# A change to a kernel

A Trainium2 kernel in Tile for eight cores. Each change is traced through the code before it is run; then its result is given, and at the end why.

## The inputs

From the reference program:

~~~python
kernel_name = 'mk_adj_resnorm_d1_adj_r2_368dfd'
_drawn_inputs = setup_float32
def setup_float32(seed: int=0):
    np.random.seed(seed)
    _w = jnp.asarray
    def _rec_inputs():
        import jax
        import jax.numpy as jnp
        _gk = jax.random.key(0)
        x = -0.0005963 + 1.001 * jax.random.normal(jax.random.fold_in(_gk, 1), (2048, 256), jnp.float32)
        _a = jax.random.bernoulli(jax.random.fold_in(_gk, 2), 0.0078125, (2048, 2048))
        _a = jnp.logical_or(_a, jnp.swapaxes(_a, -1, -2))
        _a = jnp.logical_or(_a, jnp.eye(2048, dtype=bool))
        _af = _a.astype(jnp.float32)
        adj = _af
        return (x, adj)
    x, adj = _rec_inputs()
    def _L0_gnn_setup():
        import jax, jax.numpy as jnp
        import numpy as np
        N = 3072
        D_IN = 256
        D_OUT = 256
        DENSITY = 0.005
        key = jax.random.key(0)
        ks = jax.random.split(key, 12)
        x = jax.random.normal(ks[0], (N, D_IN), dtype=jnp.float32)
        adj_a = (jax.random.uniform(ks[1], (N, N)) < DENSITY).astype(jnp.float32)
        adj_b = (jax.random.uniform(ks[2], (N, N)) < DENSITY).astype(jnp.float32)
        W_sa = jax.random.normal(ks[3], (D_IN, D_OUT), dtype=jnp.float32) * (1.414 / np.sqrt(D_IN + D_OUT))
        a_sa = jax.random.normal(ks[4], (1, 2 * D_OUT), dtype=jnp.float32) * (1.414 / np.sqrt(1 + 2 * D_OUT))
        stdv = 1.0 / np.sqrt(D_OUT)
        W_gcnb = jax.random.uniform(ks[5], (D_IN, D_OUT), minval=-stdv, maxval=stdv, dtype=jnp.float32)
        b_gcnb = jax.random.uniform(ks[6], (D_OUT,), minval=-stdv, maxval=stdv, dtype=jnp.float32)
        s = 1.0 / np.sqrt(2 * D_IN)
        Wa = jax.random.uniform(ks[7], (1, 2 * D_IN), minval=-s, maxval=s, dtype=jnp.float32)
        ba = jax.random.uniform(ks[8], (1,), minval=-s, maxval=s, dtype=jnp.float32)
        Wb = jax.random.uniform(ks[9], (1, 2 * D_IN), minval=-s, maxval=s, dtype=jnp.float32)
        bb = jax.random.uniform(ks[10], (1,), minval=-s, maxval=s, dtype=jnp.float32)
        return {'x': x, 'adj_a': adj_a, 'adj_b': adj_b, 'W_sa': W_sa, 'a_sa': a_sa, 'W_gcnb': W_gcnb, 'b_gcnb': b_gcnb, 'Wa': Wa, 'ba': ba, 'Wb': Wb, 'bb': bb}
    _L0_gnn_all = _L0_gnn_setup()
    _L0_gnn_in = {k: v for k, v in _L0_gnn_all.items() if k in ('W_sa', 'a_sa', 'W_gcnb', 'b_gcnb', 'Wa', 'ba', 'Wb', 'bb')}
    del _L0_gnn_all
    return {'x': x, 'adj': adj, 'L0_gnn_W_sa': _L0_gnn_in['W_sa'], 'L0_gnn_a_sa': _L0_gnn_in['a_sa'], 'L0_gnn_W_gcnb': _L0_gnn_in['W_gcnb'], 'L0_gnn_b_gcnb': _L0_gnn_in['b_gcnb'], 'L0_gnn_Wa': _L0_gnn_in['Wa'], 'L0_gnn_ba': _L0_gnn_in['ba'], 'L0_gnn_Wb': _L0_gnn_in['Wb'], 'L0_gnn_bb': _L0_gnn_in['bb']}
def setup_float32(seed=0):
    import zlib
    import numpy as np
    out = dict(_drawn_inputs(seed))
    spreads = {}
    factors = {'L0_gnn_a_sa': 5.401, 'L0_gnn_b_gcnb': 8.0, 'L0_gnn_Wa': 4.394}
    for name, (base, spread) in spreads.items():
        noise = np.random.default_rng([zlib.crc32(name.encode()), seed]).standard_normal(out[name].shape)
        drawn = base * np.exp(spread * noise) if base else spread * noise
        out[name] = jnp.asarray(drawn.astype(out[name].dtype))
    for name, factor in factors.items():
        out[name] = (out[name] * factor).astype(out[name].dtype)
    return out
def setup_inputs():
    return {k: jnp.asarray(v).astype(jnp.bfloat16) for k, v in setup_float32(0).items()}
~~~

## The kernel

This version passes the check below.

~~~python
import math
import concourse.bass as bass
import concourse.tile as tile
from concourse import mybir
from concourse.libnrt import ArmIdentity
from concourse.masks import make_identity
from concourse.replica_groups import get_dma_mask_from_physical, logical_to_physical_core_id
BF = mybir.dt.bfloat16
F32 = mybir.dt.float32
ACT = mybir.ActivationFunctionType
ALU = mybir.AluOpType
AX = mybir.AxisListType
P = 128
N = 2048
D = 256
R = 256
NT = N // P
NODE = 128
NWARM = 10
def input_shard_spec():
    return {"adj": (("core_a", "core_b", "hbm"), None)}
def kernel(tc, ins, outs):
    nc = tc.nc
    x, adj = ins["x"], ins["adj"]
    W_sa, a_sa = ins["L0_gnn_W_sa"], ins["L0_gnn_a_sa"]
    W_g, b_g = ins["L0_gnn_W_gcnb"], ins["L0_gnn_b_gcnb"]
    Wa, ba, Wb, bb = (ins["L0_gnn_" + k] for k in ("Wa", "ba", "Wb", "bb"))
    out = outs[0]
    PE, V, S, G = nc.tensor, nc.vector, nc.scalar, nc.gpsimd
    def mm(o, l, r, start=False, stop=False):
        PE.matmul(o, lhsT=l, rhs=r, start=start, stop=stop, skip_group_check=True)
    with (
        tc.sbuf_pool(name="sb", bufs=1) as sb,
        tc.psum_pool(name="ps", bufs=1) as ps,
        tc.manual_schedule(),
    ):
        wsa = sb.tile([P, 2, D], BF, name="wsa")
        acol = sb.tile([P, 4], BF, name="acol")
        arow = sb.tile([1, 2 * D], BF, name="arow")
        xown = sb.tile([P, 2, D], BF, name="xown")
        x_sb = sb.tile([P, NT, D], BF, name="x_sb")
        adj_sb = sb.tile([P, 2, N], BF, name="adj_sb")
        wgx = sb.tile([P, 2, D + 2], BF, name="wgx")
        brow = sb.tile([P, 2], BF, name="brow")
        bbc = sb.tile([P, D], BF, name="bbc")
        vb = sb.tile([P, 2, D], F32, name="vb")
        half = sb.tile([P, 1], F32, name="half")
        wab = sb.tile([P, 2, 2], BF, name="wab")
        wxl = sb.tile([P, 2, 2], BF, name="wxl")
        wcol = sb.tile([P, 2, 4], BF, name="wcol")
        slp = sb.tile([P, 2, 2], BF, name="slp")
        ident = sb.tile([P, P], BF, name="ident")
        ones = sb.tile([P, R], BF, name="ones")
        mhalf = sb.tile([P, 2], F32, name="mhalf")
        lneps = sb.tile([P, 1], F32, name="lneps")
        every = [sb.tile([P, 7, D], BF, name=f"every{t}") for t in range(2)]
        mine = [sb.tile([P, D], BF, name=f"mine{t}") for t in range(2)]
        st = sb.tile([P, 2, 9], F32, name="st")
        junk = sb.tile([P, 1], F32, name="junk")
        sro = sb.tile([P, 2], F32, name="sro")
        srg = sb.tile([P, 8, 2], F32, name="srg")
        def load_x(eng, lo, hi):
            eng.dma_start(out=x_sb[:, lo:hi, :], in_=x[P * lo : P * hi, :].rearrange("(t p) d -> p t d", p=P))
        def load_adj(eng, q):
            eng.dma_start(
                out=adj_sb[:, :, 512 * q : 512 * q + 512],
                in_=adj[:, 512 * q : 512 * q + 512].rearrange("(t p) j -> p t j", t=2),
            )
        nc.sync.dma_start(out=wsa[:], in_=W_sa.rearrange("(c p) d -> p c d", p=P))
        load_adj(nc.sync, 0)
        nc.sync.dma_start(out=arow[:], in_=a_sa[:, :])
        pid = S.partition_id()
        S.dma_start(out=xown[:], in_=x[bass.ds(pid * R, R), :].rearrange("(t p) d -> p t d", t=2))
        load_x(nc.sync, 0, 4)
        load_adj(nc.sync, 1)
        load_adj(nc.sync, 2)
        load_x(nc.sync, 4, 8)
        load_x(nc.sync, 8, 12)
        V.memset(ones[:], 1.0)
        V.memset(brow[:], 0.0)
        make_identity(nc, ident[:])
        G.memset(mhalf[:], -0.5)
        G.memset(half[:], 0.5)
        G.memset(lneps[:], math.log(1e-5))
        S.activation(junk[:], lneps[:], ACT.Exp)
        for t in range(2):
            V.memset(every[t][:], 0.0)
        V.memset(st[:, :, 6:8], 0.0)
        V.memset(st[:, :, 8:9], 4e-5 * D)
        pm = ps.tile([P, 512], F32, name="pm")
        psl = ps.tile([P, 512], F32, name="psl")
        pT = ps.tile([P, 2, R], F32, name="pT")
        pP = [ps.tile([P, 512], F32, name=f"pP{c}") for c in range(2)]
        def tr_tile(dt, name):
            return ps.tile([P, 1024 if dt == BF else 512], dt, name=name, tag="tr", bufs=3)
        adjT = sb.tile([P, NT, R], BF, name="adjT")
        e1 = sb.tile([P, NT, R], BF, name="e1")
        dm = sb.tile([P, NT, R], BF, name="dm")
        e2 = sb.tile([P, NT, R], BF, name="e2")
        xd = sb.tile([P, NT, D], BF, name="xd")
        dj = sb.tile([P, NT], F32, name="dj")
        djb = sb.tile([P, NT], BF, name="djb")
        xTo = sb.tile([P, 2, R], BF, name="xTo")
        eps = sb.tile([P, 2], F32, name="eps")
        wsaT = sb.tile([P, 2, D], BF, name="wsaT")
        Tb = sb.tile([P, 2, R], BF, name="Tb")
        gate = sb.tile([P, 2, 4], F32, name="gate")
        v1 = sb.tile([P, 2, D], F32, name="v1")
        Pb = sb.tile([P, 2, R], BF, name="Pb")
        rs = sb.tile([P, 2], F32, name="rs")
        x2 = sb.tile([P, 2, D], BF, name="x2")
        mv = sb.tile([P, 2, 2], F32, name="mv")
        rstd = sb.tile([P, 2], F32, name="rstd")
        z = [sb.tile([P, D], F32, name=f"z{t}") for t in range(2)]
        th = [sb.tile([P, D], BF, name=f"th{t}") for t in range(2)]
        y = [sb.tile([P, D], BF, name=f"y{t}") for t in range(2)]
        pas = {}
        def warm(n):
            for _ in range(n):
                mm(pP[1][:, 0:R], ones[:, 0:P], ones[:], start=True, stop=True)
        def nsr(j):
            return srg[:, j // 2, j % 2 : j % 2 + 1]
        def scaled_x(eng, lo, hi):
            for j in range(lo, hi):
                eng.tensor_scalar(xd[:, j, :], x_sb[:, j, :], dj[:, j : j + 1], 0.0, op0=ALU.mult, op1=ALU.add)
        def adj_transposes(q, lo=0, hi=4, into=None):
            dst = tr_tile(BF, f"pa{q}")[:] if into is None else into
            for u in range(lo, hi):
                pas[4 * q + u] = dst
                j = 4 * q + u
                for t in range(2):
                    PE.transpose(
                        dst[:, u * R + t * P : u * R + t * P + P], adj_sb[:, t, j * P : j * P + P], ident[:]
                    )
        def adj_evac(q, copy, lo=0, hi=4):
            copy(adjT[:, 4 * q + lo : 4 * q + hi, :].rearrange("p t i -> p (t i)"), pas[4 * q + lo][:, R * lo : R * hi])
        def t_mms(q, lo=0, hi=4):
            for j in range(4 * q + lo, 4 * q + hi):
                for c in range(2):
                    mm(pT[:, c, :], x_sb[:, j, c * P : c * P + P], adjT[:, j, :],
                       start=j == 0 and c == 0, stop=j == NT - 1)
        def rowsums(q, t):
            for j in range(4 * q, 4 * q + 4):
                mm(pm[:, t : t + 1], e2[:, j, t * P : t * P + P], djb[:, j : j + 1],
                   start=j == 0 and t == 0, stop=j == NT - 1)
        def p_mms(q, lo=0, hi=R, cs=(0, 1), tiles=range(4)):
            for j in (4 * q + u for u in tiles):
                for c in cs:
                    mm(pP[c][:, lo:hi], xd[:, j, c * P : c * P + P], e2[:, j, lo:hi],
                       start=j == 0, stop=j == NT - 1)
        def exps(q, lo=0, hi=4):
            for j in range(4 * q + lo, 4 * q + hi):
                S.activation(e1[:, j, :], psl[:, 0:R], ACT.Exp, bias=nsr(j))
        def masks(q):
            js = slice(4 * q, 4 * q + 4)
            V.tensor_scalar(dm[:, js, :], adjT[:, js, :], 0.0, None, op0=ALU.not_equal)
        def mins(q, by_half=False, hs=(0, 1)):
            for h in hs:
                if by_half:
                    w = (slice(None), slice(4 * q, 4 * q + 4), slice(P * h, P * h + P))
                else:
                    w = (slice(None), slice(4 * q + 2 * h, 4 * q + 2 * h + 2), slice(None))
                V.tensor_tensor(e2[w], e1[w], dm[w], op=ALU.min)
        with tc.collective(replica_groups=[list(range(8))], shared_outs=[srg[:]], sems=1) as cc:
            for o, src in enumerate((ba, bb)):
                G.dma_start(out=brow[0:1, o : o + 1], in_=src.rearrange("(o d) -> o d", o=1))
            warm(NWARM)
            ptw = tr_tile(BF, "ptw")
            for dc in range(2):
                for kc in range(2):
                    PE.transpose(
                        ptw[:, dc * D + kc * P : dc * D + kc * P + P], wsa[:, kc, dc * P : dc * P + P], ident[:]
                    )
            V.tensor_copy(wsaT[:].rearrange("p a b -> p (a b)"), ptw[:, 0:512])
            adj_transposes(0, 0, 2)
            pac = pm[:, 8:12]
            for c in range(4):
                mm(pac[:, c : c + 1], arow[:, P * c : P * c + P], ones[0:1, 0:1], start=c == 0, stop=True)
            V.tensor_copy(acol[:], pac)
            adj_evac(0, S.copy, 0, 2)
            pxo = [tr_tile(BF, "pxo"), pP[0][:].bitcast(BF)]
            for kc in range(2):
                for t in range(2):
                    PE.transpose(pxo[kc][:, t * P : t * P + P], xown[:, t, kc * P : kc * P + P], ident[:])
            pw = pm[:, 16:20].rearrange("p (k s) -> p k s", k=2)
            for kc in range(2):
                for dc in range(2):
                    mm(pw[:, kc, :], wsaT[:, dc, kc * P : kc * P + P],
                       acol[:].rearrange("p (s c) -> p c s", s=2)[:, dc, :],
                       start=kc == 0 and dc == 0, stop=dc == 1)
            V.tensor_copy(xTo[:, 0, :], pxo[0][:, 0:R])
            V.tensor_scalar(wcol[:, :, 0:2], pw, -0.99, None, op0=ALU.mult)
            V.tensor_copy(xTo[:, 1, :], pxo[1][:, 0:R])
            V.scalar_tensor_tensor(
                wcol[:, :, 2:4], in0=pw, scalar=-0.99, in1=wcol[:, :, 0:2], op0=ALU.mult, op1=ALU.subtract
            )
            adj_transposes(0, 2, 4, into=tr_tile(BF, "pa0b")[:])
            adj_evac(0, S.copy, 2, 4)
            t_mms(0, 0, 1)
            psc = pm[:, 32:36].rearrange("p (t s) -> p t s", t=2)
            for t in range(2):
                for k, (kc, v) in enumerate(((0, 0), (1, 0), (0, 2), (1, 2))):
                    mm(psc[:, t, :], xTo[:, kc, t * P : t * P + P], wcol[:, kc, v : v + 2],
                       start=t == 0 and k == 0, stop=k == 3)
            V.tensor_copy(sro[:], psc[:, :, 1])
            V.memset(adj_sb[:, 0, 1536:1537], 0.0)
            t_mms(0, 1, 2)
            inc = cc.remote_dma_broadcast_einops(srg[:], sro[:], remote_sem=cc.sems[0], repeat="R p f -> S p R f")
            load_adj(nc.sync, 3)
            load_x(nc.sync, 12, 16)
            nc.sync.dma_start(out=wgx[:, :, 0:D], in_=W_g.rearrange("(c p) d -> p c d", p=P))
            nc.sync.dma_start(out=bbc[:], in_=b_g.rearrange("(o d) -> o d", o=1).to_broadcast([P, D]))
            with nc.allow_non_contiguous_dma(reason="small columns"):
                for g, w in enumerate((Wa, Wb)):
                    cols = w.rearrange("o (c p) -> p (o c)", p=P)
                    nc.sync.dma_start(out=wab[:, :, g], in_=cols[:, 0:2])
                    nc.sync.dma_start(out=wxl[:, :, g], in_=cols[:, 2:4])
            cc.wait_inc(cc.sems[0], inc, acquire=[srg[:]])
        with tc.collective(replica_groups=[list(range(8))], shared_outs=[every[0][:], every[1][:]], sems=4) as cc:
            V.tensor_copy(slp[:, :, 0], psc[:, :, 0])
            V.tensor_tensor(slp[:, :, 1], psc[:, :, 0], slp[:, :, 0], op=ALU.subtract)
            S.activation(eps[:], psc[:, :, 0], ACT.Exp, bias=lneps[:], scale=-0.01 / 0.99)
            adj_transposes(1)
            adj_evac(1, V.tensor_copy)
            for t in range(2):
                for v in range(2):
                    mm(psl[:, t * P : t * P + P], slp[:, t, v : v + 1].to_broadcast([P, P]), ident[:],
                       start=t == 0 and v == 0, stop=v == 1)
            adj_transposes(2)
            t_mms(0, 2, 4)
            S.activation(dj[:], srg[:].rearrange("p a b -> p (a b)"), ACT.Exp, scale=0.01 / 0.99)
            G.tensor_copy(djb[:], dj[:])
            scaled_x(G, 0, 14)
            G.tensor_copy(wgx[:, :, D : D + 2], wab[:])
            exps(0)
            adj_evac(2, V.tensor_copy)
            masks(0)
            masks(1)
            t_mms(1)
            mins(0)
            exps(1)
            masks(2)
            t_mms(2)
            adj_transposes(3)
            mins(1, hs=(0,))
            adj_evac(3, V.tensor_copy)
            mins(1, hs=(1,))
            exps(2)
            p_mms(0)
            for t in range(2):
                rowsums(0, t)
            masks(3)
            t_mms(3)
            mins(2)
            scaled_x(V, 14, 16)
            p_mms(1)
            for t in range(2):
                rowsums(1, t)
            exps(3, 0, 2)
            exps(3, 2, 4)
            S.copy(Tb[:], pT[:])
            V.tensor_scalar(x2[:], xown[:], 2.0, None, op0=ALU.mult)
            mins(3, by_half=True)
            pv = [tr_tile(F32, f"pv{t}") for t in range(2)]
            def value_mms(t):
                ts = slice(t * P, t * P + P)
                mm(pv[t][:, D : D + 2], ones[:, 0:P], brow[:], start=True)
                for c in range(2):
                    mm(pv[t][:, D : D + 2], xTo[:, c, ts], wxl[:, c, :])
                for c in range(2):
                    mm(pv[t][:, 0 : D + 2], Tb[:, c, ts], wgx[:, c, :], stop=c == 1)
            def gates(t):
                S.activation(gate[:, t, 0:2], pv[t][:, D : D + 2], ACT.Tanh, scale=0.5)
            def value_bias(t):
                V.tensor_tensor(vb[:, t, :], pv[t][:, 0:D], bbc[:], op=ALU.add)
            def value_gate(t):
                S.activation(gate[:, t, 0:2], gate[:, t, 0:2], ACT.Identity, bias=half[:], scale=0.5)
            def value_scale(t):
                S.activation(v1[:, t, :], vb[:, t, :], ACT.Copy, scale=gate[:, t, 1:2])
            rowsums(2, 0)
            p_mms(2, 0, P)
            value_mms(0)
            gates(0)
            rowsums(3, 0)
            p_mms(3, 0, P)
            value_mms(1)
            pu = [tr_tile(F32, "pu0"), pT[:].rearrange("p a b -> p (a b)")]
            def evac_p(t, c, eng):
                ts = slice(t * P, t * P + P)
                eng(Pb[:, c, ts], pP[c][:, ts])
            def rs_add(t):
                V.tensor_add(rs[:, t : t + 1], pm[:, t : t + 1], eps[:, t : t + 1])
            def rs_inv(t):
                V.reciprocal(rs[:, t : t + 1], rs[:, t : t + 1])
            def rs_gate(t):
                V.tensor_mul(rs[:, t : t + 1], rs[:, t : t + 1], gate[:, t, 0:1])
            def u_mms(t):
                for c in range(2):
                    mm(pu[t][:, 0:D], Pb[:, c, t * P : t * P + P], wsa[:, c, :], start=c == 0, stop=c == 1)
            def gated(t):
                V.scalar_tensor_tensor(
                    z[t][:], in0=pu[t][:, 0:D], scalar=rs[:, t : t + 1], in1=v1[:, t, :], op0=ALU.mult, op1=ALU.add
                )
                S.activation(th[t][:], z[t][:], ACT.Tanh, scale=0.5)
            def norm_y(t):
                V.tensor_tensor(y[t][:], th[t][:], x2[:, t, :], op=ALU.add)
            def norm_rstd(t):
                V.bn_aggr(mv[:, t, :], st[:, t, :])
                if t == 0:
                    G.tensor_tensor(rstd[:, 0:1], mv[:, 0, 1:2], mhalf[:, 0:1], op=ALU.pow)
                else:
                    S.activation(rstd[:, 1:2], mv[:, 1, 1:2], ACT.Abs_reciprocal_sqrt)
            def norm_out(t):
                V.tensor_scalar(
                    mine[t][:], y[t][:], mv[:, t, 0:1], rstd[:, t : t + 1], op0=ALU.subtract, op1=ALU.mult
                )
            def send(t):
                for arm in tc.SwitchCoreId([mybir.EngineType.Pool], n=NODE):
                    rank = arm.logical % 8
                    base = arm.logical - rank
                    if rank == 0:
                        if t == 0:
                            cc.wait_entry_barrier(synchronizes=[every[0][:], every[1][:]])
                        incs = 0
                        for r in range(1, 8):
                            m = get_dma_mask_from_physical(logical_to_physical_core_id(base + r), arm.pa.phys)
                            incs += m.bit_count()
                        cc.wait_inc(cc.sems[t], incs, acquire=[every[t][:]])
                    else:
                        dst = ArmIdentity(logical_to_physical_core_id(base), n=NODE)
                        m = get_dma_mask_from_physical(arm.pa.phys, dst.pa.phys)
                        cc.remote_dma(
                            every[t][:, rank - 1, :], mine[t][:], remote_sem=cc.sems[t], local_sem=cc.sems[2 + t],
                            pid=dst.pa.pnc, routing_id=dst.pa.rid, dma_engine_mask=m,
                        )
            def sends_done():
                for arm in tc.SwitchCoreId([mybir.EngineType.Pool], n=NODE):
                    rank = arm.logical % 8
                    if rank:
                        dst = logical_to_physical_core_id(arm.logical - rank)
                        m = get_dma_mask_from_physical(arm.pa.phys, dst)
                        for t in range(2):
                            cc.wait_inc(cc.sems[2 + t], m.bit_count(), acquire_for_writing=[mine[t][:]])
            value_gate(0)
            rs_add(0)
            value_bias(0)
            rs_inv(0)
            evac_p(0, 0, V.tensor_copy)
            evac_p(0, 1, S.copy)
            rs_gate(0)
            value_scale(0)
            rowsums(2, 1)
            rowsums(3, 1)
            u_mms(0)
            value_bias(1)
            gates(1)
            value_gate(1)
            p_mms(2, P, R)
            gated(0)
            value_scale(1)
            rs_add(1)
            p_mms(3, P, R, cs=(0,))
            p_mms(3, P, R, cs=(1,))
            rs_inv(1)
            evac_p(1, 0, V.tensor_copy)
            norm_y(0)
            evac_p(1, 1, S.copy)
            rs_gate(1)
            u_mms(1)
            V.bn_stats(st[:, 0, 0:6], y[0][:])
            norm_rstd(0)
            gated(1)
            norm_out(0)
            norm_y(1)
            send(0)
            V.bn_stats(st[:, 1, 0:6], y[1][:])
            norm_rstd(1)
            norm_out(1)
            send(1)
            sent = G.memset(junk[:], 0.0)
            sends_done()
        oview = out.rearrange("(r t p) d -> t p r d", t=2, p=P)
        for t in range(2):
            nc.sync.dma_start(out=oview[t, :, 0, :], in_=mine[t][:])
        stores = [nc.sync.dma_start(out=oview[t, :, 1:8, :], in_=every[t][:]) for t in range(2)]
        tc.add_manual_dep(stores[0].ins, sent.ins.name,
            mybir.DependencyInfo(mybir.DependencyClass.Sync, mybir.DependencyReason.DATA), reason="sends first")
~~~

## The check

Each version is built for the chip and then run in the instruction-level simulator with its race detector on. The run must end, and the outputs must be finite and agree with the reference within bounds. A version can fail by a data race, a semaphore race, a deadlock, NaN or inf, wrong values, a read of memory that it has not written, or a refusal by the build. The simulator fills memory that was never written with NaN and refuses most reads of bytes that still belong to an earlier tile. Tile gives a tile its slot at its first write; tiles of one tag take their slots in the order in which the code first writes them, while other ready work may be reordered; a deadlock over slots is found when the kernel is built.

## Change 1, to the kernel above

~~~diff
--- before.py
+++ after.py
@@ -45,8 +45,7 @@
         bbc = sb.tile([P, D], BF, name="bbc")
         vb = sb.tile([P, 2, D], F32, name="vb")
         half = sb.tile([P, 1], F32, name="half")
-        wab = sb.tile([P, 2, 2], BF, name="wab")
-        wxl = sb.tile([P, 2, 2], BF, name="wxl")
+        wc = sb.tile([P, 2, 4], BF, name="wc")
         wcol = sb.tile([P, 2, 4], BF, name="wcol")
         slp = sb.tile([P, 2, 2], BF, name="slp")
         ident = sb.tile([P, P], BF, name="ident")
@@ -59,6 +58,7 @@
         junk = sb.tile([P, 1], F32, name="junk")
         sro = sb.tile([P, 2], F32, name="sro")
         srg = sb.tile([P, 8, 2], F32, name="srg")
+        dhg = [sb.tile([P, 8, D + 2], BF, name=f"dhg{t}") for t in range(2)]
         def load_x(eng, lo, hi):
             eng.dma_start(out=x_sb[:, lo:hi, :], in_=x[P * lo : P * hi, :].rearrange("(t p) d -> p t d", p=P))
         def load_adj(eng, q):
@@ -90,23 +90,21 @@
         pm = ps.tile([P, 512], F32, name="pm")
         psl = ps.tile([P, 512], F32, name="psl")
         pT = ps.tile([P, 2, R], F32, name="pT")
-        pP = [ps.tile([P, 512], F32, name=f"pP{c}") for c in range(2)]
+        pz = [ps.tile([P, 512], F32, name=f"pz{t}") for t in range(2)]
         def tr_tile(dt, name):
             return ps.tile([P, 1024 if dt == BF else 512], dt, name=name, tag="tr", bufs=3)
         adjT = sb.tile([P, NT, R], BF, name="adjT")
         e1 = sb.tile([P, NT, R], BF, name="e1")
         dm = sb.tile([P, NT, R], BF, name="dm")
         e2 = sb.tile([P, NT, R], BF, name="e2")
-        xd = sb.tile([P, NT, D], BF, name="xd")
-        dj = sb.tile([P, NT], F32, name="dj")
-        djb = sb.tile([P, NT], BF, name="djb")
+        down = sb.tile([P, 2], F32, name="down")
+        dho = [sb.tile([P, D + 2], BF, name=f"dho{t}") for t in range(2)]
         xTo = sb.tile([P, 2, R], BF, name="xTo")
         eps = sb.tile([P, 2], F32, name="eps")
         wsaT = sb.tile([P, 2, D], BF, name="wsaT")
         Tb = sb.tile([P, 2, R], BF, name="Tb")
         gate = sb.tile([P, 2, 4], F32, name="gate")
         v1 = sb.tile([P, 2, D], F32, name="v1")
-        Pb = sb.tile([P, 2, R], BF, name="Pb")
         rs = sb.tile([P, 2], F32, name="rs")
         x2 = sb.tile([P, 2, D], BF, name="x2")
         mv = sb.tile([P, 2, 2], F32, name="mv")
@@ -117,12 +115,9 @@
         pas = {}
         def warm(n):
             for _ in range(n):
-                mm(pP[1][:, 0:R], ones[:, 0:P], ones[:], start=True, stop=True)
+                mm(pz[1][:, 0:R], ones[:, 0:P], ones[:], start=True, stop=True)
         def nsr(j):
             return srg[:, j // 2, j % 2 : j % 2 + 1]
-        def scaled_x(eng, lo, hi):
-            for j in range(lo, hi):
-                eng.tensor_scalar(xd[:, j, :], x_sb[:, j, :], dj[:, j : j + 1], 0.0, op0=ALU.mult, op1=ALU.add)
         def adj_transposes(q, lo=0, hi=4, into=None):
             dst = tr_tile(BF, f"pa{q}")[:] if into is None else into
             for u in range(lo, hi):
@@ -139,29 +134,27 @@
                 for c in range(2):
                     mm(pT[:, c, :], x_sb[:, j, c * P : c * P + P], adjT[:, j, :],
                        start=j == 0 and c == 0, stop=j == NT - 1)
-        def rowsums(q, t):
-            for j in range(4 * q, 4 * q + 4):
-                mm(pm[:, t : t + 1], e2[:, j, t * P : t * P + P], djb[:, j : j + 1],
-                   start=j == 0 and t == 0, stop=j == NT - 1)
-        def p_mms(q, lo=0, hi=R, cs=(0, 1), tiles=range(4)):
-            for j in (4 * q + u for u in tiles):
-                for c in cs:
-                    mm(pP[c][:, lo:hi], xd[:, j, c * P : c * P + P], e2[:, j, lo:hi],
-                       start=j == 0, stop=j == NT - 1)
-        def exps(q, lo=0, hi=4):
-            for j in range(4 * q + lo, 4 * q + hi):
+        def p_mms(t, par, qs=range(4)):
+            for j in (4 * q + 2 * u + par for q in qs for u in range(2)):
+                mm(pz[t][:, 0 : D + 1], e2[:, j, t * P : t * P + P], dhg[par][:, j // 2, 0 : D + 1],
+                   start=j == 0, stop=j == NT - 1)
+        def exps(par, qs):
+            for j in (4 * q + 2 * u + par for q in qs for u in range(2)):
                 S.activation(e1[:, j, :], psl[:, 0:R], ACT.Exp, bias=nsr(j))
         def masks(q):
             js = slice(4 * q, 4 * q + 4)
             V.tensor_scalar(dm[:, js, :], adjT[:, js, :], 0.0, None, op0=ALU.not_equal)
-        def mins(q, by_half=False, hs=(0, 1)):
-            for h in hs:
-                if by_half:
-                    w = (slice(None), slice(4 * q, 4 * q + 4), slice(P * h, P * h + P))
-                else:
-                    w = (slice(None), slice(4 * q + 2 * h, 4 * q + 2 * h + 2), slice(None))
-                V.tensor_tensor(e2[w], e1[w], dm[w], op=ALU.min)
-        with tc.collective(replica_groups=[list(range(8))], shared_outs=[srg[:]], sems=1) as cc:
+        def mins(par, q):
+            w = (slice(None), slice(4 * q + par, 4 * q + 4, 2), slice(None))
+            V.tensor_tensor(e2[w], e1[w], dm[w], op=ALU.min)
+        def own_rows(t):
+            S.activation(dho[t][:, 0:D], pz[1][:, t * D : t * D + D], ACT.Copy, scale=down[:, t : t + 1])
+            G.tensor_copy(dho[t][:, D : D + 2], down[:, t : t + 1].to_broadcast([P, 2]))
+        def spread(t):
+            return cc.remote_dma_broadcast_einops(
+                dhg[t][:], dho[t][:], remote_sem=cc.sems[1 + t], repeat="R p f -> S p R f"
+            )
+        with tc.collective(replica_groups=[list(range(8))], shared_outs=[srg[:], dhg[0][:], dhg[1][:]], sems=3) as cc:
             for o, src in enumerate((ba, bb)):
                 G.dma_start(out=brow[0:1, o : o + 1], in_=src.rearrange("(o d) -> o d", o=1))
             warm(NWARM)
@@ -178,7 +171,7 @@
                 mm(pac[:, c : c + 1], arow[:, P * c : P * c + P], ones[0:1, 0:1], start=c == 0, stop=True)
             V.tensor_copy(acol[:], pac)
             adj_evac(0, S.copy, 0, 2)
-            pxo = [tr_tile(BF, "pxo"), pP[0][:].bitcast(BF)]
+            pxo = [tr_tile(BF, "pxo"), pz[0][:].bitcast(BF)]
             for kc in range(2):
                 for t in range(2):
                     PE.transpose(pxo[kc][:, t * P : t * P + P], xown[:, t, kc * P : kc * P + P], ident[:])
@@ -208,65 +201,63 @@
             inc = cc.remote_dma_broadcast_einops(srg[:], sro[:], remote_sem=cc.sems[0], repeat="R p f -> S p R f")
             load_adj(nc.sync, 3)
             load_x(nc.sync, 12, 16)
+            with nc.allow_non_contiguous_dma(reason="small columns"):
+                for g, w in enumerate((Wa, Wb)):
+                    nc.sync.dma_start(out=wc[:, g, :], in_=w.rearrange("o (c p) -> p (o c)", p=P))
             nc.sync.dma_start(out=wgx[:, :, 0:D], in_=W_g.rearrange("(c p) d -> p c d", p=P))
             nc.sync.dma_start(out=bbc[:], in_=b_g.rearrange("(o d) -> o d", o=1).to_broadcast([P, D]))
-            with nc.allow_non_contiguous_dma(reason="small columns"):
-                for g, w in enumerate((Wa, Wb)):
-                    cols = w.rearrange("o (c p) -> p (o c)", p=P)
-                    nc.sync.dma_start(out=wab[:, :, g], in_=cols[:, 0:2])
-                    nc.sync.dma_start(out=wxl[:, :, g], in_=cols[:, 2:4])
-            cc.wait_inc(cc.sems[0], inc, acquire=[srg[:]])
-        with tc.collective(replica_groups=[list(range(8))], shared_outs=[every[0][:], every[1][:]], sems=4) as cc:
             V.tensor_copy(slp[:, :, 0], psc[:, :, 0])
             V.tensor_tensor(slp[:, :, 1], psc[:, :, 0], slp[:, :, 0], op=ALU.subtract)
-            S.activation(eps[:], psc[:, :, 0], ACT.Exp, bias=lneps[:], scale=-0.01 / 0.99)
+            S.activation(down[:], psc[:, :, 1], ACT.Exp, scale=0.01 / 0.99)
+            for t in range(2):
+                for kc in range(2):
+                    mm(pz[1][:, t * D : t * D + D], xTo[:, kc, t * P : t * P + P], wsa[:, kc, :],
+                       start=t == 0 and kc == 0, stop=kc == 1)
+            own_rows(0)
+            incs = [inc, spread(0)]
             adj_transposes(1)
             adj_evac(1, V.tensor_copy)
             for t in range(2):
                 for v in range(2):
                     mm(psl[:, t * P : t * P + P], slp[:, t, v : v + 1].to_broadcast([P, P]), ident[:],
                        start=t == 0 and v == 0, stop=v == 1)
+            S.activation(eps[:], psc[:, :, 0], ACT.Exp, bias=lneps[:], scale=-0.01 / 0.99)
+            own_rows(1)
+            incs.append(spread(1))
+            for sem, n, buf in zip(cc.sems, incs, (srg, dhg[0], dhg[1])):
+                cc.wait_inc(sem, n, acquire=[buf[:]])
+        with tc.collective(replica_groups=[list(range(8))], shared_outs=[every[0][:], every[1][:]], sems=4) as cc:
             adj_transposes(2)
+            adj_evac(2, V.tensor_copy)
             t_mms(0, 2, 4)
-            S.activation(dj[:], srg[:].rearrange("p a b -> p (a b)"), ACT.Exp, scale=0.01 / 0.99)
-            G.tensor_copy(djb[:], dj[:])
-            scaled_x(G, 0, 14)
-            G.tensor_copy(wgx[:, :, D : D + 2], wab[:])
-            exps(0)
-            adj_evac(2, V.tensor_copy)
+            exps(0, range(4))
+            t_mms(1)
+            adj_transposes(3)
+            t_mms(2)
+            t_mms(3)
+            G.tensor_copy(wgx[:, :, D : D + 2], wc[:, :, 0:2].rearrange("p g c -> p c g"))
             masks(0)
             masks(1)
             t_mms(1)
-            mins(0)
-            exps(1)
+            mins(0, 0)
+            mins(0, 1)
             masks(2)
-            t_mms(2)
-            adj_transposes(3)
-            mins(1, hs=(0,))
             adj_evac(3, V.tensor_copy)
-            mins(1, hs=(1,))
-            exps(2)
-            p_mms(0)
-            for t in range(2):
-                rowsums(0, t)
+            mins(0, 2)
             masks(3)
-            t_mms(3)
-            mins(2)
-            scaled_x(V, 14, 16)
-            p_mms(1)
-            for t in range(2):
-                rowsums(1, t)
-            exps(3, 0, 2)
-            exps(3, 2, 4)
-            S.copy(Tb[:], pT[:])
+            mins(0, 3)
+            exps(1, range(4))
+            for q in range(4):
+                mins(1, q)
+                if q == 2:
+                    V.tensor_copy(Tb[:].rearrange("p a b -> p (a b)"), pT[:].rearrange("p a b -> p (a b)"))
             V.tensor_scalar(x2[:], xown[:], 2.0, None, op0=ALU.mult)
-            mins(3, by_half=True)
             pv = [tr_tile(F32, f"pv{t}") for t in range(2)]
             def value_mms(t):
                 ts = slice(t * P, t * P + P)
                 mm(pv[t][:, D : D + 2], ones[:, 0:P], brow[:], start=True)
                 for c in range(2):
-                    mm(pv[t][:, D : D + 2], xTo[:, c, ts], wxl[:, c, :])
+                    mm(pv[t][:, D : D + 2], xTo[:, c, ts], wc[:, :, 2 + c])
                 for c in range(2):
                     mm(pv[t][:, 0 : D + 2], Tb[:, c, ts], wgx[:, c, :], stop=c == 1)
             def gates(t):
@@ -277,29 +268,21 @@
                 S.activation(gate[:, t, 0:2], gate[:, t, 0:2], ACT.Identity, bias=half[:], scale=0.5)
             def value_scale(t):
                 S.activation(v1[:, t, :], vb[:, t, :], ACT.Copy, scale=gate[:, t, 1:2])
-            rowsums(2, 0)
-            p_mms(2, 0, P)
+            p_mms(0, 0)
             value_mms(0)
-            gates(0)
-            rowsums(3, 0)
-            p_mms(3, 0, P)
             value_mms(1)
-            pu = [tr_tile(F32, "pu0"), pT[:].rearrange("p a b -> p (a b)")]
-            def evac_p(t, c, eng):
-                ts = slice(t * P, t * P + P)
-                eng(Pb[:, c, ts], pP[c][:, ts])
+            p_mms(0, 1)
+            p_mms(1, 0)
+            p_mms(1, 1)
             def rs_add(t):
-                V.tensor_add(rs[:, t : t + 1], pm[:, t : t + 1], eps[:, t : t + 1])
+                V.tensor_add(rs[:, t : t + 1], pz[t][:, D : D + 1], eps[:, t : t + 1])
             def rs_inv(t):
                 V.reciprocal(rs[:, t : t + 1], rs[:, t : t + 1])
             def rs_gate(t):
                 V.tensor_mul(rs[:, t : t + 1], rs[:, t : t + 1], gate[:, t, 0:1])
-            def u_mms(t):
-                for c in range(2):
-                    mm(pu[t][:, 0:D], Pb[:, c, t * P : t * P + P], wsa[:, c, :], start=c == 0, stop=c == 1)
             def gated(t):
                 V.scalar_tensor_tensor(
-                    z[t][:], in0=pu[t][:, 0:D], scalar=rs[:, t : t + 1], in1=v1[:, t, :], op0=ALU.mult, op1=ALU.add
+                    z[t][:], in0=pz[t][:, 0:D], scalar=rs[:, t : t + 1], in1=v1[:, t, :], op0=ALU.mult, op1=ALU.add
                 )
                 S.activation(th[t][:], z[t][:], ACT.Tanh, scale=0.5)
             def norm_y(t):
@@ -341,38 +324,25 @@
                         m = get_dma_mask_from_physical(arm.pa.phys, dst)
                         for t in range(2):
                             cc.wait_inc(cc.sems[2 + t], m.bit_count(), acquire_for_writing=[mine[t][:]])
-            value_gate(0)
+            for t in range(2):
+                gates(t)
+                value_gate(t)
+                value_bias(t)
+                value_scale(t)
             rs_add(0)
-            value_bias(0)
             rs_inv(0)
-            evac_p(0, 0, V.tensor_copy)
-            evac_p(0, 1, S.copy)
             rs_gate(0)
-            value_scale(0)
-            rowsums(2, 1)
-            rowsums(3, 1)
-            u_mms(0)
-            value_bias(1)
-            gates(1)
-            value_gate(1)
-            p_mms(2, P, R)
             gated(0)
-            value_scale(1)
-            rs_add(1)
-            p_mms(3, P, R, cs=(0,))
-            p_mms(3, P, R, cs=(1,))
-            rs_inv(1)
-            evac_p(1, 0, V.tensor_copy)
             norm_y(0)
-            evac_p(1, 1, S.copy)
-            rs_gate(1)
-            u_mms(1)
             V.bn_stats(st[:, 0, 0:6], y[0][:])
             norm_rstd(0)
+            norm_out(0)
+            send(0)
+            rs_add(1)
+            rs_inv(1)
+            rs_gate(1)
             gated(1)
-            norm_out(0)
             norm_y(1)
-            send(0)
             V.bn_stats(st[:, 1, 0:6], y[1][:])
             norm_rstd(1)
             norm_out(1)
~~~

### Trace

1. The diff in order.
 - `wab` and `wxl` become one `wc` [P,2,4].
 - `dhg` is added: two tiles [P,8,258] BF.
 - `pP` becomes `pz`, two PSUM banks. `xd`, `dj`, `djb` and `Pb` go; `down` and `dho` come.
 - `scaled_x`, `rowsums`, `evac_p` and `u_mms` go. `p_mms`, `exps` and `mins` become parity-indexed.
 - `own_rows` and `spread` are new. The first collective gets three shared outs and `sems=3`.
 - `pxo[1]` aliases `pz[0]`. The `wc` DMAs move before `wgx`.
 - `down`, the own rows and `slp` move into the first collective, with three waits at its end.
 - In the second collective the transposes, evacuations, `t_mms`, masks, mins and exps are reordered.
 - `rs_add` and `gated` read `pz`. The tail is reordered.

2. `wc`. Does each reader get the right bytes? `wc[:, g, :]` receives four columns, `w[128c+p]` at index c. The old `wab` held `cols[:, 0:2]`, and the new copy is `wc[:, :, 0:2].rearrange("p g c -> p c g")`, shape [P,2,2], matching `wgx[:, :, D : D + 2]`. `wxl[:, c, :]` becomes `wc[:, :, 2 + c]`, [P,2] with step 4. The two DMAs, g=0 and g=1, fill all eight columns before either reader in the code. This closes.

3. Own rows. For t=0 the output is `pz[1][:, 0:256]`, for t=1 it is columns 256:512: one 2 KiB bank. Does the second group lose its start? `start=t == 0 and kc == 0` clears the whole bank's bits once. Then t=1, kc=0 finds its columns' bits clear and overwrites, and kc=1 adds. The Trainium skill's PSUM page states this idiom for disjoint columns. `own_rows` reads PSUM on ScalarE, which is legal; the GpSimd copy reads only `down` in SBUF. `down` is exp of `psc[:, :, 1]`, the value formerly sent and exponentiated after reception. `dho` columns 0:256 and 256:258 are both written before `spread`.

4. Broadcast indices. `dhg[t][:, r, :]` receives rank r's tile t, node rows 256r+128t. `p_mms` takes `dhg[par][:, j // 2]`: j=0 par 0 is rank 0 tile 0; j=7 par 1 is rank 3 tile 1; j=15 par 1 is rank 7 tile 1. These match the tile order. Semaphores: `sems[0]` for `srg`, `sems[1]` and `sems[2]` for the two `dhg`; `zip` waits each against its own count and acquires the matching buffer. No two streams share one. This closes on the `zip` line.

5. Output matmuls. `pz[t][:, 0 : D + 1]` is 257 fp32, inside a bank. For t=0 par 0, j runs 0,2,4,…,14 with start at 0; par 1 runs 1,3,…,15 with stop at 15. Sixteen products accumulate and column 256 sums `e2*down`, the row sum. `pz[1]` restarts at its own j=0, after `own_rows(1)` read it; that read is a tracked dependency. `pz[0]` was read as `pxo[1]` earlier, likewise tracked.

6. Parity loops. `exps(0, range(4))` covers j = 0,2,…,14; `exps(1, …)` covers 1,3,…,15. `mins(par, q)` slices `4q+par : 4q+4 : 2`, so q=0 par 1 gives 1,3 and q=3 par 1 gives 13,15. All sixteen `e2` tiles are written before `p_mms`. `masks(3)` follows `adj_evac(3)` and precedes `mins(0, 3)`. Nothing is left over here.

7. Transpose tag. First writes are ptw, pa0, pxo, pa0b, pa1, pa2, pa3, pv0, pv1 over three slots. pa3 takes pa0b's slot, whose evacuation is earlier; pv0 and pv1 follow pa1's and pa2's evacuations. Fixed banks pm, psl, pT, pz0, pz1 plus three make eight. No cycle shows.

8. The reordered second collective, as it reads after the change:
 `adj_transposes(2)`, `adj_evac(2, V.tensor_copy)`, `t_mms(0, 2, 4)`, `exps(0, range(4))`, `t_mms(1)`, `adj_transposes(3)`, `t_mms(2)`, `t_mms(3)`, the `wgx` copy, `masks(0)`, `masks(1)`, `t_mms(1)`, `mins(0, 0)`, `mins(0, 1)`, `masks(2)`, `adj_evac(3, V.tensor_copy)`.
 Who writes `adjT[:, 12:16, :]` before `t_mms(3)`? `t_mms(3)` runs j=12..15 and reads `adjT[:, j, :]` as the moving operand. The writer is `adj_evac(3)`, q=3, lo=0, hi=4, columns 12:16, and it stands after `t_mms(3)`. Earlier evacuations wrote 0:2, 2:4, 4:8 and 8:12 only. `adj_transposes(3)` writes the PSUM tile, not `adjT`.

9. Could dependency tracking put the evacuation first? The read precedes the write in the code, so the tracked edge is write-after-read: `adj_evac(3)` waits for the matmuls. The block is also inside `tc.manual_schedule()`. `adjT` is a single-slot tile that already has its slot from `adj_evac(0, S.copy, 0, 2)`, so the code reaches the simulator with bytes 12*256*2 onward, 2 KiB per partition, never written.

10. What follows: the memory holds NaN, j=12 multiplies it into `pT`, `Tb` copies `pT`, `value_mms` carries it to `pv`, the gates and the outputs. The read itself comes first.

11. A second fault: `t_mms(1)` occurs twice, once added and once kept as context after `masks(1)`. Tiles j=4..7 have `start` false, so they add again to `pT`: finite but wrong sums if nothing else failed.

12. Tail. `gates`, `value_gate`, `value_bias`, `value_scale` run after both `value_mms`. `gated(t)` reads one PSUM input, `pz[t]`; `v1` and `rs` are SBUF. `th`, `y`, `mv` and `mine` are written before use, and `send(0)` follows `norm_out(0)`. No new fault.

13. Weighing. The read of `adjT[:, 12:16, :]` in `t_mms(3)` before `adj_evac(3)` is certain on every schedule and comes before any compared output; its NaN is its consequence, and the doubled `t_mms(1)` would show only later. The forecast is a refusal for reading memory never written, with a NaN report as the nearest alternative form.

Verdict before the run: it reads memory that it has not written, or goes out of bounds (chance of passing: 2 in 100).

### Result

The version read memory that it had not written, or went out of bounds.

~~~text
concourse.bass_interp.WorkerFailure: Worker process crashed during simulation: 1 (exit code 1), 2 (exit code 1), 3 (exit code 1), 4 (exit code 1), 5 (exit code 1), 6 (exit code 1), 7 (exit code 1), 8 (exit code 1)
Worker 1 raised RuntimeError: Attempt to read data for sbuf tensor adjT_160 (id: 34) accessed memory that's uninitialized
(The other workers' errors are in this exception's `raised`, and on stderr.)
~~~

## Trying a fix

Step 8 found it: `adjT_160` is `adjT`, whose tiles 12 to 15 `t_mms(3)` reads before `adj_evac(3, V.tensor_copy)`. Moving the products behind that evacuation keeps the Vector order. Step 11's second `t_mms(1)`, which would double tiles 4 to 7 in `pT`, goes too.

~~~diff
--- before.py
+++ after.py
@@ -235,13 +235,12 @@
             adj_transposes(3)
             t_mms(2)
-            t_mms(3)
             G.tensor_copy(wgx[:, :, D : D + 2], wc[:, :, 0:2].rearrange("p g c -> p c g"))
             masks(0)
             masks(1)
-            t_mms(1)
             mins(0, 0)
             mins(0, 1)
             masks(2)
             adj_evac(3, V.tensor_copy)
+            t_mms(3)
             mins(0, 2)
             masks(3)
~~~

Each of the sixteen `adjT` tiles is now evacuated before its product, and each product enters `pT` once before `Tb` copies it. The evacuation waits only for transposes that precede `t_mms(2)`, so no cycle forms. No tile or semaphore is added. What remains is what the stopped run could have hidden: the two new broadcasts, the stepped slices in `mins`, and bf16 rounding of `dho`. None shows a fault in the code, so a pass is likely. Chance of passing: 87 in 100.

The patched version passed the check.

The pass confirms the three changed lines together, not the removal of `t_mms(1)` alone; the patched version was not run on a chip. The patch cures the fault and gives up only `t_mms(3)`'s early place; raising the evacuation above it would also do. "The evacuation waits only for transposes" is false: in Vector's order it also follows `mins(0, 0)` and `mins(0, 1)`, which need the first four activations of `exps(0, range(4))`, those of tiles 0, 2, 4 and 6. That still closes no cycle.

## Why change 1 failed

The deciding rule is that a read must follow its writer in code order: a tracked dependency orders a read after a write only when the write stands first, and otherwise makes the write wait for the read. It comes from the code together with the message. Before the change, `adj_evac(3, V.tensor_copy)` stood ahead of `t_mms(3)`, and `t_mms(1)` occurred once.

A chip would be harmed too (not run): the matmuls would multiply whatever SBUF held there, and the sums reach the outputs through `pT` and `Tb`.

The trace in hindsight. The forecast was right. Step 8 decided it by asking who writes `adjT[:, 12:16, :]` before `t_mms(3)`, and its list of earlier evacuations holds.

The doubled `t_mms(1)` of step 11 is real in the code, but no run reached its effect; the patched version lacks it, since the later call is deleted. The pass also bears out, for the simulator, what steps 2 to 7 closed: the `wc` columns, own rows, rank indices, semaphores, output sums, parity loops and the slots of the transpose tag.

To carry over. When matmul calls are moved past evacuations in a reordering, list for each call the tile range it reads and find the copy that writes that range earlier in the code; also count that each accumulating call appears once.
